# A change to a kernel

A Trainium2 kernel in Tile for eight cores. Each change is traced through the code before it is run; then its result is given, and at the end why.

## The inputs

From the reference program:

~~~python
kernel_name = 'mk_adj_ffn_d1_adj_r2_0e735d'
~~~

The reference program's inputs, by name, type and shape, before any split over the cores:

~~~text
x: bfloat16 [32, 256, 128]
adj: bfloat16 [256, 256]
L0_gnn_Wg0: bfloat16 [128, 128]
L0_gnn_bg0: bfloat16 [128]
L0_gnn_Wg1: bfloat16 [128, 128]
L0_gnn_bg1: bfloat16 [128]
L0_gnn_Wih: bfloat16 [4, 512, 128]
L0_gnn_Whh: bfloat16 [4, 512, 128]
L0_gnn_bih: bfloat16 [4, 512]
L0_gnn_bhh: bfloat16 [4, 512]
L0_ffn_router_w: bfloat16 [32, 128]
L0_ffn_router_b: bfloat16 [32]
L0_ffn_W1: bfloat16 [32, 128, 32]
L0_ffn_b1: bfloat16 [32, 32]
L0_ffn_W2: bfloat16 [32, 32, 128]
L0_ffn_b2: bfloat16 [32, 128]
~~~

## The kernel

This version passes the check below.

~~~python
from concourse import mybir
import concourse.bass as bass
F = mybir.ActivationFunctionType
ALU = mybir.AluOpType
f32 = mybir.dt.float32
bf = mybir.dt.bfloat16
f16 = mybir.dt.float16
u32 = mybir.dt.uint32
EPS = 1e-5
BIG = 1e30
NB = 4
T = 256
D = 128
def input_shard_spec():
    return {"x": (("core_a", "core_b", "hbm"), None, None)}
def kernel(tc, ins, outs):
    nc = tc.nc
    v, a, g, pe = nc.vector, nc.scalar, nc.gpsimd, nc.tensor
    out = outs[0]
    P = "L0_gnn_"
    Q = "L0_ffn_"
    x = ins["x"]
    with (
        tc.tile_pool(name="const", bufs=1) as cp,
        tc.tile_pool(name="work", bufs=2) as wp,
        tc.tile_pool(name="psum", bufs=1, space=bass.MemoryType.PSUM) as pp,
        tc.tile_pool(name="psumg", bufs=1, space=bass.MemoryType.PSUM) as pg,
    ):
        def ps(n="ps", tag="ga", bufs=4, dt=f32):
            return pp.tile([128, 512 if dt == f32 else 1024], dt, tag=tag, name=n, bufs=bufs)
        rot = [0]
        def psw(n="pw", dt=f32):
            rot[0] ^= 1
            return ps(n, ("fs", "po")[rot[0]], 1, dt)
        def psg(b, n="gates"):
            return pg.tile([128, 512], f32, tag=f"g{b}", name=n, offset=2048 * b)
        def psg2(q, n="gates2"):
            return pg.tile([128, 4, 256], f32, tag=f"gg{q}", name=n, offset=4096 * q)
        def psh(n="pk", dt=f32):
            return ps(n, "fh", 2, dt)
        X = cp.tile([128, NB, 2, D], bf, name="X")
        X2 = cp.tile([128, 2, 4, D], bf, name="X2")
        adjn = cp.tile([128, 2, T], bf, name="adjn")
        Wg0 = cp.tile([128, D], bf, name="Wg0")
        Wg1 = cp.tile([128, D], bf, name="Wg1")
        bg0b = cp.tile([128, D], bf, name="bg0b")
        bg1b = cp.tile([128, D], bf, name="bg1b")
        Wih = cp.tile([128, 4, 4, D], bf, name="Wih")
        Whh = cp.tile([128, 3, 4, D], bf, name="Whh")
        BT = cp.tile([128, 4, D], bf, name="BT")
        rw = cp.tile([32, D], bf, name="rw")
        rbb = cp.tile([128, 32], bf, name="rbb")
        W1 = cp.tile([128, 32, 32], bf, name="W1")
        W2 = cp.tile([128, 8, D], bf, name="W2")
        E = cp.tile([128, 32, 32], bf, name="E")
        B2 = cp.tile([128, D], bf, name="B2")
        identb = cp.tile([128, 128], bf, name="identb")
        identh = cp.tile([128, 128], f16, name="identh")
        J = cp.tile([128, 128], bf, name="J")
        ones = cp.tile([128, 128], bf, name="ones")
        half = cp.tile([128, 2], f32, name="half")
        iota = cp.tile([128, 32], f32, name="iota")
        warm = cp.tile([128, 1], f32, name="warm")
        wz = cp.tile([128, 512], bf, name="wz")
        xv = x.rearrange("b (p t) d -> p b t d", t=2)
        wihv = ins[P + "Wih"].rearrange("s (p r) h -> p s r h", r=4)
        whhv = ins[P + "Whh"][1:4].rearrange("s (p r) h -> p s r h", r=4)
        def ld(dst, src_):
            nc.sync.dma_start(out=dst, in_=src_)
        ld(X[:, 0:1], xv[:, 0:1])
        a.dma_start(out=adjn[:], in_=ins["adj"][:, :].rearrange("(c p) s -> p c s", p=128))
        ld(X[:, 1:2], xv[:, 1:2])
        ld(X[:, 2:4], xv[:, 2:4])
        v.memset(ones[:], 1.0)
        v.memset(half[:, 0:1], 0.5)
        v.memset(half[:, 1:2], -0.5)
        v.memset(wz[:], 0.0)
        a.activation(warm[:], half[:, 0:1], F.Sigmoid)
        g.affine_select(identb[:], ones[:], pattern=[[1, 128]], compare_op=ALU.is_equal, fill=0.0, base=0, channel_multiplier=-1)
        v.memset(BT[:], 0.0)
        ld(Wg0[:], ins[P + "Wg0"][:, :])
        ld(bg0b[:], ins[P + "bg0"][None, :].to_broadcast([128, D]))
        ld(Wg1[:], ins[P + "Wg1"][:, :])
        ld(bg1b[:], ins[P + "bg1"][None, :].to_broadcast([128, D]))
        ld(Wih[:, 0:1], wihv[:, 0:1])
        ld(BT[0:128:32, :, :], ins[P + "bih"].rearrange("s (q h) -> q s h", q=4))
        ld(BT[1:128:32, :, :], ins[P + "bhh"].rearrange("s (q h) -> q s h", q=4))
        ld(Wih[:, 1:2], wihv[:, 1:2])
        ld(Whh[:, 0:1], whhv[:, 0:1])
        ld(Wih[:, 2:4], wihv[:, 2:4])
        ld(Whh[:, 1:3], whhv[:, 1:3])
        ld(W1[:], ins[Q + "W1"].rearrange("e d j -> d e j"))
        ld(rw[:], ins[Q + "router_w"][:, :])
        ld(rbb[:], ins[Q + "router_b"][None, :].to_broadcast([128, 32]))
        ld(X2[:], x.rearrange("(q b) (w r) d -> (b w) q r d", q=2, r=4))
        ld(W2[:], ins[Q + "W2"].rearrange("e j d -> (e j) d").rearrange("(k p) d -> p k d", p=128))
        slot_q = [1, 0, 3, 2]
        IND = {}
        def mkind(N):
            IND[N] = cp.tile([128, 4 * N], bf, name=f"ind{N}")
            g.memset(IND[N][:], 0.0)
            for s_ in range(4):
                q = slot_q[s_]
                r_ = g.memset(IND[N][32 * q:32 * q + 32, s_ * N:(s_ + 1) * N], 1.0)
            return r_
        XN = cp.tile([128, NB, 2, D], f16, name="XN")
        adjT = cp.tile([128, 2, T], bf, name="adjT")
        RS = cp.tile([128, T], f16, name="RS")
        JWg0 = cp.tile([128, D], f16, name="JWg0")
        WihT = cp.tile([128, 4, 4, D], bf, name="WihT")
        WhhT = cp.tile([128, 3, 4, D], bf, name="WhhT")
        HG = cp.tile([128, NB, T], f16, name="HG")
        marks = {}
        sts = [cp.tile([128, 2, 6], f32, name=f"st{b}") for b in range(NB)]
        mvs = [cp.tile([128, 2, 2], f32, name=f"mv{b}") for b in range(NB)]
        ves = [cp.tile([128, 2], f32, name=f"ve{b}") for b in range(NB)]
        rss = [cp.tile([128, 2], f32, name=f"rs{b}") for b in range(NB)]
        zs = [cp.tile([128, T], f16, name=f"zs{b}") for b in range(NB)]
        h1s = [cp.tile([128, T], f16, name=f"h1s{b}") for b in range(NB)]
        us = [cp.tile([128, 2, D], f16, name=f"us{b}") for b in range(NB)]
        pt_ = {}
        def wtrans(src_, dst, s, eng, mk=None):
            if mk is not None:
                with tc.issue_after(mk["pe"].ins), tc.issue_after(mk["v"].ins):
                    return wtrans(src_, dst, s, eng)
            pw = psw("pw", bf)
            for r in range(4):
                pe.transpose(pw[:, r * D:(r + 1) * D], src_[:, s, r, :], identb[:])
            o = dst[:, s].rearrange("k q (h r) -> k q h r", r=4)
            i = pw[:, 0:4 * D].rearrange("k (r q h) -> k q h r", r=4, q=4)
            if eng is a:
                a.activation(o, i, F.Copy)
            else:
                v.tensor_copy(o, i)
        def stats(b):
            for t in range(2):
                v.bn_stats(out=sts[b][:, t, :], in_=X[:, b, t, :])
            for t in range(2):
                v.bn_aggr(out=mvs[b][:, t, :], in_=sts[b][:, t, :])
            v.tensor_scalar(out=ves[b][:], in0=mvs[b][:, :, 1], scalar1=EPS, scalar2=None, op0=ALU.add)
            return g.tensor_tensor(out=rss[b][:], in0=ves[b][:], in1=half[:, 1:2].to_broadcast([128, 2]), op=ALU.pow)
        def xnorm(b, eng):
            for t in range(2):
                if eng is a:
                    a.activation(XN[:, b, t, :], X[:, b, t, :], F.Copy, scale=rss[b][:, t:t + 1])
                else:
                    v.tensor_scalar(out=XN[:, b, t, :], in0=X[:, b, t, :], scalar1=rss[b][:, t:t + 1], scalar2=None, op0=ALU.mult)
        def evac(eng, o, i, relu=False):
            if eng is a:
                return a.activation(o, i, F.Relu if relu else F.Copy)
            if relu:
                return v.tensor_scalar(out=o, in0=i, scalar1=0.0, scalar2=None, op0=ALU.max)
            return v.tensor_copy(o, i)
        def fill(o):
            pe.matmul(o, lhsT=ones[:], rhs=wz[:, 0:o.shape[-1]], start=True, stop=True)
        def zmm(b, n):
            z = pt_["z", b] = psh("z")
            for _ in range(n):
                fill(z[:, 256:512])
            for t in range(2):
                pe.matmul(z[:, 0:T], lhsT=XN[:, b, t, :], rhs=adjT[:, t, :], start=(t == 0), stop=(t == 1))
        def h1a(b):
            h1 = pt_["h1", b] = psg(b, "h1")
            pe.matmul(h1[:, 0:T], lhsT=bg0b[:], rhs=RS[:], start=True, stop=False)
        def h1b(b):
            pe.matmul(pt_["h1", b][:, 0:T], lhsT=JWg0[:], rhs=zs[b][:], start=False, stop=True)
        def umm(b):
            u = pt_["u", b] = psh("u")
            for t in range(2):
                pe.matmul(u[:, t * D:(t + 1) * D], lhsT=h1s[b][:, t::2], rhs=Wg1[:], start=True, stop=True)
        def h2a(b):
            h2 = pt_["h2", b] = psg(b, "h2")
            pe.matmul(h2[:, 0:T], lhsT=bg1b[:], rhs=RS[:], start=True, stop=False)
        def h2b(b):
            for t in range(2):
                marks["pe"] = pe.matmul(pt_["h2", b][:, 0:T], lhsT=us[b][:, t, :], rhs=adjT[:, t, :], start=False, stop=(t == 1))
        def ez(b, eng):
            evac(eng, zs[b][:], pt_["z", b][:, 0:T])
        def eh1(b, eng):
            evac(eng, h1s[b][:], pt_["h1", b][:, 0:T], True)
        def eu(b, eng):
            marks["v" if eng is v else "a"] = evac(eng, us[b][:], pt_["u", b][:, 0:2 * D].rearrange("p (t d) -> p t d", t=2))
        def eh2(b, eng):
            marks["v" if eng is v else "a"] = evac(eng, HG[:, b, :], pt_["h2", b][:, 0:T], True)
        ET = mybir.EngineType
        with tc.manual_schedule(engines={ET.PE, ET.DVE, ET.Activation, ET.Pool}):
            wps = psw("wps")
            for i in range(5):
                fill(wps[:])
            stats(0)
            v.tensor_scalar(out=J[:], in0=identb[:], scalar1=1.0 / 128, scalar2=None, op0=ALU.subtract)
            pt = psw("pt_adj", bf)
            for t in range(2):
                for c in range(2):
                    pe.transpose(pt[:, t * T + c * 128:t * T + c * 128 + 128], adjn[:, c, t::2], identb[:])
            a.activation(adjT[:], pt[:, 0:2 * T].rearrange("p (t s) -> p t s", t=2), F.Copy)
            stats(1)
            mkind(128)
            wps = psw("wps2")
            fill(wps[:])
            pj = psw("pj")
            pe.matmul(pj[:, 0:D], lhsT=J[:], rhs=Wg0[:], start=True, stop=True)
            prs = psw("prs")
            for t in range(2):
                pe.matmul(prs[:, 0:T], lhsT=ones[:], rhs=adjT[:, t, :], start=(t == 0), stop=(t == 1))
            a.activation(RS[:], prs[:, 0:T], F.Copy, scale=1.0 / 128)
            a.activation(JWg0[:], pj[:, 0:D], F.Copy)
            xnorm(0, v)
            stats(2)
            zmm(0, 0)
            xnorm(1, v)
            pow_ = stats(3)
            h1a(0)
            ez(0, a)
            zmm(1, 2)
            h1b(0)
            xnorm(2, v)
            xnorm(3, v)
            eh1(0, a)
            ez(1, a)
            h1a(1)
            umm(0)
            h1b(1)
            h2a(0)
            eu(0, a)
            zmm(2, 1)
            wtrans(Wih, WihT, 0, v)
            h2b(0)
            ez(2, v)
            eh1(1, a)
            umm(1)
            h2a(1)
            h1a(2)
            eh2(0, a)
            h1b(2)
            zmm(3, 0)
            eu(1, a)
            eh1(2, v)
            h2b(1)
            ez(3, v)
            umm(2)
            h2a(2)
            h1a(3)
            eh2(1, a)
            h1b(3)
            eu(2, v)
            h2b(2)
            eh1(3, v)
            umm(3)
            h2a(3)
            eh2(2, v)
            eu(3, v)
            h2b(3)
            eh2(3, v)
        v.tensor_copy(identh[:], identb[:])
        hP = [cp.tile([128, 2 * T], f16, name=f"hP{q}") for q in range(2)]
        h4 = [cp.tile([128, 128], f16, name=f"h4_{q}") for q in range(2)]
        Cst, Hst, cnt = {}, {}, {}
        def lstm_step(b, p, N, nw, xin, hout, first, last, ck, alt=False):
            nm = f"{b}_{p}{cnt.setdefault((b, p), 0)}"
            cnt[b, p] += 1
            off = 1 if first else 0
            pt = psh("gates") if alt else psg(b)
            pe.matmul(pt[:, 0:(4 - off) * N], lhsT=BT[:, p - 1, :], rhs=IND[N][:, off * N:4 * N], start=True, stop=False)
            for s in range(off, 4):
                o = (s - off) * N
                marks["pe"] = pe.matmul(pt[:, o:o + nw], lhsT=WihT[:, p - 1, slot_q[s], :], rhs=xin, start=False, stop=first and s == 3)
            if not first:
                for s in range(4):
                    o = s * N
                    marks["pe"] = pe.matmul(pt[:, o:o + nw], lhsT=WhhT[:, p - 2, slot_q[s], :], rhs=Hst[ck][:, 0:nw], start=False, stop=s == 3)
            S = wp.tile([128, 3 * 128], f16, tag=f"S{b}", name="S" + nm)
            if first:
                CG = wp.tile([128, 2 * 128], f16, tag=f"CG{b}", name="CG")
            else:
                CG = Cst[ck]
            a.activation(CG[:, N:2 * N], pt[:, (3 - off) * N:(4 - off) * N], F.Tanh)
            a.activation(S[:, off * N:3 * N], pt[:, 0:(3 - off) * N], F.Sigmoid)
            cn = wp.tile([128, 2 * 128], f16, tag=f"CG{b}", name="c" + nm)
            if first:
                marks["v"] = v.tensor_tensor(out=cn[:, 0:N], in0=S[:, N:2 * N], in1=CG[:, N:2 * N], op=ALU.mult)
            else:
                pr_ = wp.tile([128, 2 * 128], f16, tag=f"pr{b}", name="pr" + nm)
                v.tensor_tensor(out=pr_[:, 0:2 * N], in0=S[:, 0:2 * N], in1=CG[:, 0:2 * N], op=ALU.mult)
                marks["v"] = v.tensor_tensor(out=cn[:, 0:N], in0=pr_[:, 0:N], in1=pr_[:, N:2 * N], op=ALU.add)
            tcn = wp.tile([128, 128], f16, tag=f"tc{b}", name="tc" + nm)
            a.activation(tcn[:, 0:N], cn[:, 0:N], F.Tanh)
            if last:
                v.tensor_tensor(out=hout, in0=S[:, 2 * N:2 * N + nw], in1=tcn[:, 0:nw], op=ALU.mult)
            else:
                hs = wp.tile([128, 128], f16, tag=f"hs{b}", name="hs" + nm)
                v.tensor_tensor(out=hs[:, 0:N], in0=S[:, 2 * N:3 * N], in1=tcn[:, 0:N], op=ALU.mult)
                Hst[ck] = hs
                Cst[ck] = cn
        def pair_step(q, p, t):
            first, last = t == 0, t == p - 1
            N = 170 if p == 3 else 128
            nm = f"{q}p_{p}{t}"
            off = 1 if first else 0
            hv = hP[q][:].rearrange("h (b n) -> h b n", b=2)
            nw = 256 // p
            hv = hv[:, :, 0:nw * p].rearrange("h b (w p) -> h p b w", p=p)
            xin = hv[:, t]
            hout = h4[q][:] if p == 4 else hv[:, p - 1]
            b2 = lambda ap: ap.rearrange("h (b w) -> h b w", b=2)
            if p == 3:
                gt = psg2(q)
                slots = [gt[:, s_, 0:N] for s_ in range(4)]
                banks = ((0, 1), (2, 3))
            else:
                gt = psg(2 * q + t % 2, "gates")[:].rearrange("p (s n) -> p s n", s=4)
                slots = [gt[:, s_, :] for s_ in range(4)]
                banks = ((0, 1, 2, 3),)
            for bk in banks:
                ss = [s_ for s_ in bk if s_ >= off]
                pe.matmul(gt[:, ss[0]:ss[-1] + 1, 0:N], lhsT=BT[:, p - 1, :], rhs=IND[N][:].rearrange("k (s n) -> k s n", s=4)[:, ss[0]:ss[-1] + 1, :], start=True, stop=False)
                for s_ in ss:
                    marks["pe"] = pe.matmul(b2(slots[s_]), lhsT=WihT[:, p - 1, slot_q[s_], :], rhs=xin, start=False, stop=first and s_ == ss[-1])
            if not first:
                for bk in reversed(banks):
                    for s_ in bk:
                        marks["pe"] = pe.matmul(slots[s_], lhsT=WhhT[:, p - 2, slot_q[s_], :], rhs=Hst[nmq(q)], start=False, stop=s_ == bk[-1])
            S = wp.tile([128, 3, N], f16, tag=f"SP{q}", name="S" + nm)
            if first:
                CG = wp.tile([128, 2 * N], f16, tag=f"CGP{q}", name="CG" + nm)
            else:
                CG = Cst[nmq(q)]
            a.activation(CG[:, N:2 * N], slots[3], F.Tanh)
            a.activation(S[:, off:3, :], gt[:, off:3, 0:N], F.Sigmoid)
            cn = wp.tile([128, 2 * N], f16, tag=f"CGP{q}", name="c" + nm)
            if first:
                marks["v"] = v.tensor_tensor(out=cn[:, 0:N], in0=S[:, 1, :], in1=CG[:, N:2 * N], op=ALU.mult)
            else:
                pr_ = wp.tile([128, 2 * N], f16, tag=f"prP{q}", name="pr" + nm)
                v.tensor_tensor(out=pr_[:], in0=S[:, 0:2, :].rearrange("p s n -> p (s n)"), in1=CG[:], op=ALU.mult)
                marks["v"] = v.tensor_tensor(out=cn[:, 0:N], in0=pr_[:, 0:N], in1=pr_[:, N:2 * N], op=ALU.add)
            tcn = wp.tile([128, N], f16, tag=f"tcP{q}", name="tc" + nm)
            a.activation(tcn[:], cn[:, 0:N], F.Tanh)
            if last:
                if p == 4:
                    v.tensor_tensor(out=hout, in0=S[:, 2, :], in1=tcn[:], op=ALU.mult)
                else:
                    v.tensor_tensor(out=hout, in0=b2(S[:, 2, :]), in1=b2(tcn[:]), op=ALU.mult)
            else:
                hs = wp.tile([128, N], f16, tag=f"hsP{q}", name="hs" + nm)
                v.tensor_tensor(out=hs[:], in0=S[:, 2, :], in1=tcn[:], op=ALU.mult)
                Hst[nmq(q)] = hs[:]
                Cst[nmq(q)] = cn
        def nmq(q):
            return ("pair", q)
        def both2(p, t):
            for q in range(2):
                pair_step(q, p, t)
        def hb(b):
            return hP[b // 2][:, (b % 2) * T:(b % 2 + 1) * T]
        def stage(q, p, N, nw, t):
            for b in (2 * q, 2 * q + 1):
                hv = hb(b)[:, 0:nw * p].rearrange("h (w p) -> h p w", p=p)
                last = t == p - 1
                ho = h4[q][:, (b % 2) * 64:(b % 2) * 64 + 64] if p == 4 else hv[:, p - 1, :]
                lstm_step(b, p, N, nw, hv[:, t, :], ho, t == 0, last, b)
        def stage1(q):
            for hf in range(2):
                for b in (2 * q, 2 * q + 1):
                    sl = slice(hf * 128, hf * 128 + 128)
                    lstm_step(b, 1, 128, 128, HG[:, b, sl], hb(b)[:, sl], True, True, b, alt=hf == 1)
        def both(p, N, nw, t):
            for q in range(2):
                stage(q, p, N, nw, t)
        for hf in range(2):
            for b in range(NB):
                sl = slice(hf * 128, hf * 128 + 128)
                lstm_step(b, 1, 128, 128, HG[:, b, sl], hb(b)[:, sl], True, True, b)
            if hf == 0:
                m0 = dict(marks)
        wtrans(Wih, WihT, 1, v, m0)
        wtrans(Whh, WhhT, 0, v, m0)
        with tc.issue_after(pow_.ins):
            mkind(170)
        both(2, 128, 128, 0)
        m1 = dict(marks)
        wtrans(Wih, WihT, 2, v, m1)
        both(2, 128, 128, 1)
        m1 = dict(marks)
        wtrans(Whh, WhhT, 1, v, m1)
        xT = [cp.tile([128, 4, 128], bf, name=f"xT{q}") for q in range(2)]
        Qts = [cp.tile([128, 4, 128], f16, name=f"Qt{q}") for q in range(2)]
        with tc.issue_after(pow_.ins):
            g.iota(iota[:], pattern=[[1, 32]], base=0, channel_multiplier=0, allow_small_or_imprecise_dtypes=True)
            g.memset(E[:], 0.0)
            g.memset(E[0:32], -BIG)
            g.memset(B2[:], 0.0)
            for q in range(2):
                g.memset(Qts[q][:], 0.0)
            nc.sync.dma_start(out=E[32:64], in_=ins[Q + "b1"][None, :, :].to_broadcast([32, 32, 32]))
            nc.sync.dma_start(out=B2[32:64], in_=ins[Q + "b2"][:, :])
            g.affine_select(E[0:32], E[0:32], pattern=[[1, 32], [0, 32]], compare_op=ALU.is_equal, fill=0.0, base=0, channel_multiplier=-1)
            g.affine_select(E[32:64], E[32:64], pattern=[[1, 32], [0, 32]], compare_op=ALU.is_equal, fill=0.0, base=0, channel_multiplier=-1)
        both2(3, 0)
        m2 = dict(marks)
        wtrans(Wih, WihT, 3, v, m2)
        with tc.issue_after(m2["pe"].ins), tc.issue_after(m2["v"].ins):
            for q in range(2):
                pxt = psh("pxt", bf)
                for r in range(4):
                    pe.transpose(pxt[:, r * 128:(r + 1) * 128], X2[:, q, r, :], identb[:])
                v.tensor_copy(xT[q][:], pxt[:, 0:512].rearrange("p (r n) -> p r n", r=4))
            W1c = cp.tile([128, 1024], bf, name="W1c")
            for i in range(2):
                pw1 = psh("pw1")
                pe.matmul(pw1[:], lhsT=J[:], rhs=W1[:].rearrange("p e j -> p (e j)")[:, i * 512:(i + 1) * 512], start=True, stop=True)
                a.activation(W1c[:, i * 512:(i + 1) * 512], pw1[:], F.Copy)
            RT = cp.tile([128, 32], bf, name="RT")
            Rc = cp.tile([128, 32], f16, name="Rc")
            prw = psw("prw", bf)
            pe.transpose(prw[:, 0:32], rw[:], identb[0:32, 0:32])
            v.tensor_copy(RT[:], prw[:, 0:32])
            prc = psw("prc")
            pe.matmul(prc[:, 0:32], lhsT=J[:], rhs=RT[:], start=True, stop=True)
            v.tensor_copy(Rc[:], prc[:, 0:32])
        both2(3, 1)
        m2 = dict(marks)
        wtrans(Whh, WhhT, 2, v, m2)
        both2(3, 2)
        every = [[cp.tile([128, 8, 2, D], bf, name=f"every{q}_{i}") for i in range(2)] for q in range(2)]
        ov = out.rearrange("(R q b) (w r) d -> q (b w) R r d", q=2, b=2, r=4)
        Ef = E[:].rearrange("p e j -> p (e j)")
        st_ = {}
        RR = ((0, 1), (2,), (3,))
        mines = {}
        with tc.collective(replica_groups=[list(range(8))], shared_outs=[e[:] for q in every for e in q], sems=6) as cc:
            def front(q, rr, pstag):
                nr, r0 = len(rr), rr[0]
                N = nr * 128
                n = f"_{q}{r0}"
                tail = nr == 1
                fs = ps("fs", pstag, 1) if isinstance(pstag, str) else psg(pstag, "fs")
                src_ = [h4[q][:] if r == 3 else hP[q][:, r::4] for r in rr]
                for i in range(nr):
                    pe.matmul(fs[:, i * 128:(i + 1) * 128], lhsT=src_[i], rhs=identh[:], start=True, stop=True)
                x1T = cp.tile([128, nr, 128], f16, name="x1T" + n)
                if tail:
                    v.tensor_tensor(out=x1T[:, 0, :], in0=xT[q][:, 3, :], in1=h4[q][:], op=ALU.add)
                else:
                    g.tensor_tensor(out=x1T[:], in0=xT[q][:, 0:nr, :], in1=hP[q][:].rearrange("h (n r) -> h r n", r=4)[:, 0:nr, :], op=ALU.add)
                x1 = cp.tile([128, nr, 128], f32, name="x1" + n)
                v.tensor_tensor(out=x1[:], in0=X2[:, q, r0:r0 + nr, :], in1=fs[:, 0:N].rearrange("p (r n) -> p r n", r=nr), op=ALU.add)
                st = cp.tile([128, nr, 6], f32, name="st" + n)
                mv = cp.tile([128, nr, 2], f32, name="mv" + n)
                ve = cp.tile([128, nr], f32, name="ve" + n)
                sd = cp.tile([128, nr], f32, name="sd" + n)
                rs = cp.tile([128, nr], f32, name="rs" + n)
                for i in range(nr):
                    v.bn_stats(out=st[:, i, :], in_=x1[:, i, :])
                for i in range(nr):
                    v.bn_aggr(out=mv[:, i, :], in_=st[:, i, :])
                v.tensor_scalar(out=ve[:], in0=mv[:, :, 1], scalar1=EPS, scalar2=None, op0=ALU.add)
                g.tensor_tensor(out=sd[:], in0=ve[:], in1=half[:, 0:1].to_broadcast([128, nr]), op=ALU.pow)
                pl = fs[:, 384:384 + 32 * nr]
                for i in range(nr):
                    pe.matmul(pl[:, i * 32:(i + 1) * 32], lhsT=x1T[:, i, :], rhs=Rc[:], start=True, stop=True)
                L = cp.tile([128, nr, 32], f32, name="L" + n)
                m8 = cp.tile([128, nr, 8], f32, name="m8" + n)
                i8 = cp.tile([128, nr, 8], u32, name="i8" + n)
                if tail:
                    v.scalar_tensor_tensor(out=L[:, 0, :], in0=rbb[:], scalar=sd[:, 0:1], in1=pl, op0=ALU.mult, op1=ALU.add)
                else:
                    v.tensor_tensor(out=L[:], in0=rbb[:][:, None, :].to_broadcast([128, nr, 32]), in1=sd[:][:, :, None].to_broadcast([128, nr, 32]), op=ALU.mult)
                    v.tensor_tensor(out=L[:], in0=L[:], in1=pl.rearrange("p (r e) -> p r e", r=nr), op=ALU.add)
                for i in range(nr):
                    v.max(m8[:, i, :], L[:, i, :])
                for i in range(nr):
                    v.max_index(i8[:, i, :], m8[:, i, :], L[:, i, :])
                Qt = Qts[q][:, r0:r0 + nr, :]
                v.tensor_tensor(out=Qt[:, :, 0:32], in0=iota[:][:, None, :].to_broadcast([128, nr, 32]), in1=i8[:, :, 0:1].to_broadcast([128, nr, 32]), op=ALU.not_equal)
                v.scalar_tensor_tensor(out=Qt[:, :, 32:64], in0=Qt[:, :, 0:32], scalar=0.0, in1=sd[:][:, :, None].to_broadcast([128, nr, 32]), op0=ALU.is_equal, op1=ALU.mult)
                v.reciprocal(rs[:], sd[:])
                for i in range(nr):
                    pe.matmul(fs[:, i * 128:(i + 1) * 128], lhsT=Qt[:, i, :], rhs=identh[:], start=True, stop=True)
                QT = cp.tile([128, nr, 128], f16, name="QT" + n)
                evac(a if tail else v, QT[:], fs[:, 0:N].rearrange("p (r n) -> p r n", r=nr))
                for i, r in enumerate(rr):
                    st_[q, r] = (x1[:, i, :], x1T[:, i, :], QT[:, i, :], rs[:, i:i + 1])
            def back(q, r, htags, potag):
                x1, x1T, QT, rs = st_[q, r]
                hm = wp.tile([128, 8, 128], bf, tag="hm", name=f"hm_{q}{r}", bufs=3)
                for j in range(2):
                    pk = psh("pk") if htags is None else psg(htags[j], "pk")
                    for k in range(4):
                        kk = 4 * j + k
                        pe.matmul(pk[:, k * 128:(k + 1) * 128], lhsT=W1c[:, kk * 128:(kk + 1) * 128], rhs=x1T, start=(k == 0), stop=False)
                    for k in range(4):
                        kk = 4 * j + k
                        pe.matmul(pk[:, k * 128:(k + 1) * 128], lhsT=Ef[:, kk * 128:(kk + 1) * 128], rhs=QT, start=False, stop=(k == 3))
                    evac((a, v)[j], hm[:, 4 * j:4 * j + 4, :], pk[:].rearrange("p (k n) -> p k n", k=4), True)
                po = ps("po", potag, 1)[:, 0:128]
                pe.matmul(po, lhsT=QT, rhs=B2[:], start=True, stop=False)
                for k in range(8):
                    pe.matmul(po, lhsT=hm[:, k, :], rhs=W2[:, k, :], start=False, stop=(k == 7))
                y = wp.tile([128, 128], f32, tag="y", name=f"y_{q}{r}")
                a.activation(y[:], po, F.Relu, scale=rs)
                i = (0, 0, 1, 2)[r]
                if (q, i) not in mines:
                    mines[q, i] = cp.tile([128, len(RR[i]), D], bf, name=f"mine{q}{i}")
                m = mines[q, i]
                v.tensor_tensor(out=m[:, r - RR[i][0], :], in0=x1, in1=y[:], op=ALU.add)
                if r == RR[i][-1]:
                    s = cc.sems[q * 3 + i]
                    ev = every[q][r // 2]
                    dst = ev[:] if i == 0 else ev[:, :, r - 2:r - 1, :]
                    inc = cc.remote_dma_broadcast_einops(dst, m[:], remote_sem=s, repeat="R p r f -> S p R r f")
                    cc.wait_inc(s, inc, acquire=[dst])
                if r in (1, 3):
                    nc.sync.dma_start(out=ov[q][:, :, r - 1:r + 1, :], in_=every[q][r // 2][:])
            front(0, (0, 1, 2), "fs")
            both2(4, 0)
            front(1, (0, 1, 2), "fs")
            for t in range(1, 4):
                both2(4, t)
            front(0, (3,), 0)
            front(1, (3,), 2)
            back(0, 0, None, "po")
            back(0, 1, None, "po")
            back(0, 2, None, "po")
            back(0, 3, (1, 3), "fs")
            back(1, 0, None, "po")
            back(1, 1, (0, 2), "fs")
            back(1, 2, (1, 3), "po")
            back(1, 3, None, "fs")
~~~

## The check

Each version is built for the chip and then run in the instruction-level simulator with its race detector on. The run must end, and the outputs must be finite and agree with the reference within bounds. A version can fail by a data race, a semaphore race, a deadlock, NaN or inf, wrong values, a read of memory that it has not written, or a refusal by the build. The simulator fills memory that was never written with NaN and refuses most reads of bytes that still belong to an earlier tile. Tile gives a tile its slot at its first write; tiles of one tag take their slots in the order in which the code first writes them, while other ready work may be reordered; a deadlock over slots is found when the kernel is built.

## Change 1, to the kernel above

~~~diff
--- before.py
+++ after.py
@@ -63,8 +63,8 @@
         warm = cp.tile([128, 1], f32, name="warm")
         wz = cp.tile([128, 512], bf, name="wz")
         xv = x.rearrange("b (p t) d -> p b t d", t=2)
-        wihv = ins[P + "Wih"].rearrange("s (p r) h -> p s r h", r=4)
-        whhv = ins[P + "Whh"][1:4].rearrange("s (p r) h -> p s r h", r=4)
+        wihv = ins[P + "Wih"].rearrange("s (r p) h -> p s r h", r=4)
+        whhv = ins[P + "Whh"][1:4].rearrange("s (r p) h -> p s r h", r=4)
         def ld(dst, src_):
             nc.sync.dma_start(out=dst, in_=src_)
         ld(X[:, 0:1], xv[:, 0:1])
@@ -126,12 +126,9 @@
             pw = psw("pw", bf)
             for r in range(4):
                 pe.transpose(pw[:, r * D:(r + 1) * D], src_[:, s, r, :], identb[:])
-            o = dst[:, s].rearrange("k q (h r) -> k q h r", r=4)
-            i = pw[:, 0:4 * D].rearrange("k (r q h) -> k q h r", r=4, q=4)
-            if eng is a:
-                a.activation(o, i, F.Copy)
-            else:
-                v.tensor_copy(o, i)
+            evac(eng, dst[:, s].rearrange("k r n -> k (r n)"), pw[:, 0:4 * D])
+        def gw(wt, s, q):
+            return wt[:, s, q, :]
         def stats(b):
             for t in range(2):
                 v.bn_stats(out=sts[b][:, t, :], in_=X[:, b, t, :])
@@ -264,11 +261,11 @@
             pe.matmul(pt[:, 0:(4 - off) * N], lhsT=BT[:, p - 1, :], rhs=IND[N][:, off * N:4 * N], start=True, stop=False)
             for s in range(off, 4):
                 o = (s - off) * N
-                marks["pe"] = pe.matmul(pt[:, o:o + nw], lhsT=WihT[:, p - 1, slot_q[s], :], rhs=xin, start=False, stop=first and s == 3)
+                marks["pe"] = pe.matmul(pt[:, o:o + nw], lhsT=gw(WihT, p - 1, slot_q[s]), rhs=xin, start=False, stop=first and s == 3)
             if not first:
                 for s in range(4):
                     o = s * N
-                    marks["pe"] = pe.matmul(pt[:, o:o + nw], lhsT=WhhT[:, p - 2, slot_q[s], :], rhs=Hst[ck][:, 0:nw], start=False, stop=s == 3)
+                    marks["pe"] = pe.matmul(pt[:, o:o + nw], lhsT=gw(WhhT, p - 2, slot_q[s]), rhs=Hst[ck][:, 0:nw], start=False, stop=s == 3)
             S = wp.tile([128, 3 * 128], f16, tag=f"S{b}", name="S" + nm)
             if first:
                 CG = wp.tile([128, 2 * 128], f16, tag=f"CG{b}", name="CG")
@@ -315,11 +312,11 @@
                 ss = [s_ for s_ in bk if s_ >= off]
                 pe.matmul(gt[:, ss[0]:ss[-1] + 1, 0:N], lhsT=BT[:, p - 1, :], rhs=IND[N][:].rearrange("k (s n) -> k s n", s=4)[:, ss[0]:ss[-1] + 1, :], start=True, stop=False)
                 for s_ in ss:
-                    marks["pe"] = pe.matmul(b2(slots[s_]), lhsT=WihT[:, p - 1, slot_q[s_], :], rhs=xin, start=False, stop=first and s_ == ss[-1])
+                    marks["pe"] = pe.matmul(b2(slots[s_]), lhsT=gw(WihT, p - 1, slot_q[s_]), rhs=xin, start=False, stop=first and s_ == ss[-1])
             if not first:
                 for bk in reversed(banks):
                     for s_ in bk:
-                        marks["pe"] = pe.matmul(slots[s_], lhsT=WhhT[:, p - 2, slot_q[s_], :], rhs=Hst[nmq(q)], start=False, stop=s_ == bk[-1])
+                        marks["pe"] = pe.matmul(slots[s_], lhsT=gw(WhhT, p - 2, slot_q[s_]), rhs=Hst[nmq(q)], start=False, stop=s_ == bk[-1])
             S = wp.tile([128, 3, N], f16, tag=f"SP{q}", name="S" + nm)
             if first:
                 CG = wp.tile([128, 2 * N], f16, tag=f"CGP{q}", name="CG" + nm)
@@ -367,22 +364,23 @@
         def both(p, N, nw, t):
             for q in range(2):
                 stage(q, p, N, nw, t)
+        pm = []
         for hf in range(2):
             for b in range(NB):
                 sl = slice(hf * 128, hf * 128 + 128)
                 lstm_step(b, 1, 128, 128, HG[:, b, sl], hb(b)[:, sl], True, True, b)
-            if hf == 0:
-                m0 = dict(marks)
-        wtrans(Wih, WihT, 1, v, m0)
-        wtrans(Whh, WhhT, 0, v, m0)
+                pm.append(dict(marks))
+        both(2, 128, 128, 0)
+        pm.append(dict(marks))
+        wtrans(Wih, WihT, 1, v, pm[1])
+        wtrans(Whh, WhhT, 0, v, pm[3])
         with tc.issue_after(pow_.ins):
             mkind(170)
-        both(2, 128, 128, 0)
-        m1 = dict(marks)
-        wtrans(Wih, WihT, 2, v, m1)
         both(2, 128, 128, 1)
-        m1 = dict(marks)
-        wtrans(Whh, WhhT, 1, v, m1)
+        wtrans(Wih, WihT, 2, v, pm[5])
+        wtrans(Whh, WhhT, 1, v, pm[6])
+        wtrans(Wih, WihT, 3, v, pm[7])
+        wtrans(Whh, WhhT, 2, v, pm[7])
         xT = [cp.tile([128, 4, 128], bf, name=f"xT{q}") for q in range(2)]
         Qts = [cp.tile([128, 4, 128], f16, name=f"Qt{q}") for q in range(2)]
         with tc.issue_after(pow_.ins):
@@ -396,10 +394,7 @@
             nc.sync.dma_start(out=B2[32:64], in_=ins[Q + "b2"][:, :])
             g.affine_select(E[0:32], E[0:32], pattern=[[1, 32], [0, 32]], compare_op=ALU.is_equal, fill=0.0, base=0, channel_multiplier=-1)
             g.affine_select(E[32:64], E[32:64], pattern=[[1, 32], [0, 32]], compare_op=ALU.is_equal, fill=0.0, base=0, channel_multiplier=-1)
-        both2(3, 0)
-        m2 = dict(marks)
-        wtrans(Wih, WihT, 3, v, m2)
-        with tc.issue_after(m2["pe"].ins), tc.issue_after(m2["v"].ins):
+        with tc.issue_after(pm[8]["pe"].ins), tc.issue_after(pm[8]["v"].ins):
             for q in range(2):
                 pxt = psh("pxt", bf)
                 for r in range(4):
@@ -409,7 +404,7 @@
             for i in range(2):
                 pw1 = psh("pw1")
                 pe.matmul(pw1[:], lhsT=J[:], rhs=W1[:].rearrange("p e j -> p (e j)")[:, i * 512:(i + 1) * 512], start=True, stop=True)
-                a.activation(W1c[:, i * 512:(i + 1) * 512], pw1[:], F.Copy)
+                v.tensor_copy(W1c[:, i * 512:(i + 1) * 512], pw1[:])
             RT = cp.tile([128, 32], bf, name="RT")
             Rc = cp.tile([128, 32], f16, name="Rc")
             prw = psw("prw", bf)
@@ -418,18 +413,17 @@
             prc = psw("prc")
             pe.matmul(prc[:, 0:32], lhsT=J[:], rhs=RT[:], start=True, stop=True)
             v.tensor_copy(Rc[:], prc[:, 0:32])
-        both2(3, 1)
-        m2 = dict(marks)
-        wtrans(Whh, WhhT, 2, v, m2)
-        both2(3, 2)
+        for t in range(3):
+            both2(3, t)
         every = [[cp.tile([128, 8, 2, D], bf, name=f"every{q}_{i}") for i in range(2)] for q in range(2)]
         ov = out.rearrange("(R q b) (w r) d -> q (b w) R r d", q=2, b=2, r=4)
         Ef = E[:].rearrange("p e j -> p (e j)")
-        st_ = {}
+        st_, hms = {}, {}
         RR = ((0, 1), (2,), (3,))
         mines = {}
         with tc.collective(replica_groups=[list(range(8))], shared_outs=[e[:] for q in every for e in q], sems=6) as cc:
-            def front(q, rr, pstag):
+            fr = {}
+            def f1(q, rr, pstag):
                 nr, r0 = len(rr), rr[0]
                 N = nr * 128
                 n = f"_{q}{r0}"
@@ -459,6 +453,13 @@
                 pl = fs[:, 384:384 + 32 * nr]
                 for i in range(nr):
                     pe.matmul(pl[:, i * 32:(i + 1) * 32], lhsT=x1T[:, i, :], rhs=Rc[:], start=True, stop=True)
+                fr[q, r0] = (fs, sd, rs, pl, x1, x1T)
+            def f2(q, rr):
+                nr, r0 = len(rr), rr[0]
+                N = nr * 128
+                n = f"_{q}{r0}"
+                tail = nr == 1
+                fs, sd, rs, pl, x1, x1T = fr[q, r0]
                 L = cp.tile([128, nr, 32], f32, name="L" + n)
                 m8 = cp.tile([128, nr, 8], f32, name="m8" + n)
                 i8 = cp.tile([128, nr, 8], u32, name="i8" + n)
@@ -475,15 +476,16 @@
                 v.tensor_tensor(out=Qt[:, :, 0:32], in0=iota[:][:, None, :].to_broadcast([128, nr, 32]), in1=i8[:, :, 0:1].to_broadcast([128, nr, 32]), op=ALU.not_equal)
                 v.scalar_tensor_tensor(out=Qt[:, :, 32:64], in0=Qt[:, :, 0:32], scalar=0.0, in1=sd[:][:, :, None].to_broadcast([128, nr, 32]), op0=ALU.is_equal, op1=ALU.mult)
                 v.reciprocal(rs[:], sd[:])
-                for i in range(nr):
-                    pe.matmul(fs[:, i * 128:(i + 1) * 128], lhsT=Qt[:, i, :], rhs=identh[:], start=True, stop=True)
+                fh_ = fs[:].bitcast(f16)
+                for i in range(nr):
+                    pe.transpose(fh_[:, i * 128:(i + 1) * 128], Qt[:, i, :], identh[:])
                 QT = cp.tile([128, nr, 128], f16, name="QT" + n)
-                evac(a if tail else v, QT[:], fs[:, 0:N].rearrange("p (r n) -> p r n", r=nr))
+                evac(a if tail else v, QT[:], fh_[:, 0:N].rearrange("p (r n) -> p r n", r=nr))
                 for i, r in enumerate(rr):
                     st_[q, r] = (x1[:, i, :], x1T[:, i, :], QT[:, i, :], rs[:, i:i + 1])
-            def back(q, r, htags, potag):
+            def hid(q, r, htags):
                 x1, x1T, QT, rs = st_[q, r]
-                hm = wp.tile([128, 8, 128], bf, tag="hm", name=f"hm_{q}{r}", bufs=3)
+                hm = hms[q, r] = wp.tile([128, 8, 128], bf, tag="hm", name=f"hm_{q}{r}", bufs=3)
                 for j in range(2):
                     pk = psh("pk") if htags is None else psg(htags[j], "pk")
                     for k in range(4):
@@ -493,7 +495,10 @@
                         kk = 4 * j + k
                         pe.matmul(pk[:, k * 128:(k + 1) * 128], lhsT=Ef[:, kk * 128:(kk + 1) * 128], rhs=QT, start=False, stop=(k == 3))
                     evac((a, v)[j], hm[:, 4 * j:4 * j + 4, :], pk[:].rearrange("p (k n) -> p k n", k=4), True)
-                po = ps("po", potag, 1)[:, 0:128]
+            def w2(q, r, potag):
+                x1, x1T, QT, rs = st_[q, r]
+                hm = hms[q, r]
+                po = (ps("po", potag, 1) if isinstance(potag, str) else psg(potag, "po"))[:, 0:128]
                 pe.matmul(po, lhsT=QT, rhs=B2[:], start=True, stop=False)
                 for k in range(8):
                     pe.matmul(po, lhsT=hm[:, k, :], rhs=W2[:, k, :], start=False, stop=(k == 7))
@@ -512,18 +517,32 @@
                     cc.wait_inc(s, inc, acquire=[dst])
                 if r in (1, 3):
                     nc.sync.dma_start(out=ov[q][:, :, r - 1:r + 1, :], in_=every[q][r // 2][:])
-            front(0, (0, 1, 2), "fs")
+            G = (0, 1, 2)
+            f1(0, G, "fs")
             both2(4, 0)
-            front(1, (0, 1, 2), "fs")
-            for t in range(1, 4):
-                both2(4, t)
-            front(0, (3,), 0)
-            front(1, (3,), 2)
-            back(0, 0, None, "po")
-            back(0, 1, None, "po")
-            back(0, 2, None, "po")
-            back(0, 3, (1, 3), "fs")
-            back(1, 0, None, "po")
-            back(1, 1, (0, 2), "fs")
-            back(1, 2, (1, 3), "po")
-            back(1, 3, None, "fs")
+            f2(0, G)
+            both2(4, 1)
+            f1(1, G, "fs")
+            both2(4, 2)
+            f2(1, G)
+            both2(4, 3)
+            for r in range(2):
+                hid(0, r, None)
+                w2(0, r, "po")
+            with tc.manual_schedule(engines={ET.PE}):
+                hid(0, 2, None)
+                f1(0, (3,), "fs")
+                hid(1, 0, (1, 3))
+                w2(0, 2, "po")
+                f1(1, (3,), 0)
+                hid(1, 1, None)
+                f2(0, (3,))
+                w2(1, 0, 2)
+                hid(1, 2, (1, 3))
+                f2(1, (3,))
+                w2(1, 1, "po")
+                hid(0, 3, None)
+                w2(1, 2, 2)
+                hid(1, 3, (1, 3))
+                w2(0, 3, "po")
+                w2(1, 3, 2)
~~~

### Trace

1. The diff, in order.
 - `wihv`/`whhv`: rows regrouped from `(p r)` to `(r p)`; feeds `Wih`, `Whh`.
 - `wtrans`: the permuting copy becomes a flat `evac` of `pw[:, 0:4 * D]` (PSUM tags "fs"/"po"); new `gw`.
 - `lstm_step`, `pair_step`: weight slices go through `gw`.
 - Middle of the kernel: `pm` list, `both(2, 128, 128, 0)` moved, most `wtrans` calls moved, anchors become `pm[...]`.
 - The `pxt`/`W1c`/`Rc` block moves before `both2(3, 0)`; `W1c` copies go to VectorE.
 - `front` splits into `f1`/`f2` through `fr`; the `Qt` transposes become `pe.transpose` into `fh_`, an f16 view of `fs`.
 - `back` splits into `hid`/`w2` through `hms`; `po` may use a `psg` bank.
 - The tail has a new order, with a manual PE schedule.

2. Weight layout. Old: partition p, index r held row 4p+r, and the copy `"k (r q h) -> k q h r"` put row q*128+4h+r at gate q, column 4h+r. New: partition p, index r holds row r*128+p. Each `pe.transpose(pw[:, r * D:(r + 1) * D], ...)` gives columns r*128+p, and the flat copy puts them at `dst[:, s]` gate r, column p. For row 300 the old gives gate 2, column 44; the new gives r=2, p=44. These agree. `Whh` has the same form over s 0..2.

3. `evac` is defined below `wtrans` but before the first call, inside the manual block. With `eng` = v it is `v.tensor_copy` from bf16 PSUM to bf16 SBUF, 512 elements on both sides. VectorE may read PSUM in any dtype, so the operands are legal. `gw(wt, s, q)` returns `wt[:, s, q, :]`, the same slice as before.

4. Moved calls: who writes each `WihT`/`WhhT` slice before its first read? `wtrans(Wih, WihT, 0, v)` is in the manual block and serves p=1: `gw(WihT, 0, ...)`. The eight p=1 steps (hf 0..1, b 0..3) append `pm[0]`..`pm[7]`, and read slice 0 only. That much is sound.

5. The next line is `both(2, 128, 128, 0)`. By hand: `both` calls `stage(0, 2, 128, 128, 0)`, which calls `lstm_step(0, 2, 128, 128, hv[:, 0, :], ..., True, False, 0)`. There p=2, off=1, and s=1,2,3 issue `lhsT=gw(WihT, p - 1, slot_q[s])`, that is `WihT[:, 1, 0, :]`, `WihT[:, 1, 3, :]`, `WihT[:, 1, 2, :]`. Then b=1, 2 and 3 read the same slices.

6. Has anything written `WihT[:, 1]` by then? The only writer of that slice is `wtrans(Wih, WihT, 1, v, pm[1])`, and it now comes after `both(2, 128, 128, 0)` and after `pm.append`. In the version before, that call stood above `both(2, 128, 128, 0)`. No other line names `WihT` as a destination.

7. Can the scheduler lift the transposes and copy ahead, as the early anchor `pm[1]` suggests? `tc.issue_after` only adds lower bounds: the instructions come no earlier than `pm[1]`. Dependencies follow the order in which the code traces accesses. A matmul reading `WihT[:, 1]` traced first, then a copy writing it, is write-after-read, so the copy must wait for the twelve reading matmuls. The transposes into `pw` may run early, but the copy may not. The reads therefore meet unwritten bytes on every schedule.

8. Do those bytes hold anything? `WihT` is a `const` tile with its own name, bufs=1, and it has its slot from the s=0 write. Slice 1 covers bytes 1024..2047 of each partition's 4096, and the s=0 copy writes 0..1023. Slice 1 is untouched SBUF, which the simulator fills with NaN. The first matmul at s=1 reads it as the stationary operand. If the read itself were let through, `pt`, then `CG`, `S` and `hP` would become NaN.

9. Other slices. `WhhT[:, 0]` is written by `wtrans(Whh, WhhT, 0, v, pm[3])` before `both(2, 128, 128, 1)`. Slices `WihT` 2 and 3 and `WhhT` 1 and 2 are written before `for t in range(3): both2(3, t)`. `IND[170]` comes from `mkind(170)` before p=3; `IND[128]` was made earlier. The reads at p=2, t=1 of `WihT[:, 1]` follow its write. Only the p=2, t=0 reads precede theirs. `pm` indices reach 8, and nine entries exist.

10. `pxt` block: `X2`, `rw`, `W1`, `J` are loaded or made earlier, and `xT`, `W1c`, `Rc` are written before `f1` and `hid`. The `W1c` copy now reads fp32 PSUM on VectorE, which is legal.

11. `f2`: `fh_` is `fs[:].bitcast(f16)`, 1024 columns. Transposes write at most 384 f16 columns, bytes 0..767. The logits `pl` start at fp32 column 384, byte 1536, so data do not overlap. The Trainium skill says a 2-byte transpose fills whole words pairwise; 128 contiguous columns make aligned pairs. The earlier `fs` data were read by the `x1` add, traced first. Output and input are both f16.

12. Tail slots. `hm` has bufs=3 and first writes run (0,0),(0,1),(0,2),(1,0),(1,1),(1,2),(0,3),(1,3). The fourth reuses (0,0), whose `w2` came before. The fifth needs (0,1), also done. The sixth needs (0,2), whose `w2(0, 2, "po")` precedes. The seventh needs (1,0), after `w2(1, 0, 2)`; the eighth needs (1,1), after `w2(1, 1, "po")`. No cycle on the PE queue here.

13. Tail banks: `f1(0, (3,), "fs")` holds "fs" until `f2(0, (3,))`, with no other "fs" request between. `f1(1, (3,), 0)` holds g0 until `f2(1, (3,))`; `hid` uses g1 and g3, `w2` uses g2. Nothing clashes.

14. Ranking. The one fault found is the read of `WihT[:, 1]` in `both(2, 128, 128, 0)`, issued before its only writer and held there by write-after-read. It is certain on every schedule. The forecast is a read of never-written memory; the NaN fill makes a NaN report the nearest alternative, but that is the consequence, later than the read.

Verdict before the run: it reads memory that it has not written, or goes out of bounds (chance of passing: 3 in 100).

### Result

The version read memory that it had not written, or went out of bounds.

~~~text
concourse.bass_interp.WorkerFailure: Worker process crashed during simulation: 1 (exit code 1), 2 (exit code 1), 3 (exit code 1), 4 (exit code 1), 5 (exit code 1), 6 (exit code 1), 7 (exit code 1), 8 (exit code 1)
Worker 1 raised RuntimeError: Attempt to read data for sbuf tensor WihT_161 (id: 34) accessed memory that's uninitialized
(The other workers' errors are in this exception's `raised`, and on stderr.)
~~~

## Trying a fix

Step 6 found this fault, and steps 7 and 8 hold with it: the tensor `WihT_161` (id 34) named by Worker 1 is `WihT`, whose slice 1 `both(2, 128, 128, 0)` reads before `wtrans(Wih, WihT, 1, v, pm[1])` is traced. All eight workers crashed.

~~~diff
--- before.py
+++ after.py
@@ -371,7 +371,7 @@
                 lstm_step(b, 1, 128, 128, HG[:, b, sl], hb(b)[:, sl], True, True, b)
                 pm.append(dict(marks))
+        wtrans(Wih, WihT, 1, v, pm[1])
         both(2, 128, 128, 0)
         pm.append(dict(marks))
-        wtrans(Wih, WihT, 1, v, pm[1])
         wtrans(Whh, WhhT, 0, v, pm[3])
         with tc.issue_after(pow_.ins):
~~~

With the write traced first, the twelve stationary reads at p=2, t=0 wait for the copy into slice 1. `pm[1]` already exists there, and `pm[8]` still marks the end of that step. The order of `psw` calls and the SBUF and PSUM totals do not change. The remaining slices are written before their reads. The risk is a fault in the reordered tail, which the crash may have hidden; the banks and `hm` slots recounted there leave none visible. Chance of passing: 88 in 100.

The patched version passed the check.

The run confirms that the patched order builds, ends without a race and agrees with the reference; it was not run on a chip. The patch cures the fault: the step-0 reads of p=2 now wait for the write they need. It takes back only the move of that one call below `both(2, 128, 128, 0)`; its anchor `pm[1]` and the rest of the change stay. Any place after `pm[1]` exists and above that `both` call would also supply the order.

## Why change 1 failed

Tile takes a dependency in the order in which the code traces the accesses, and an `issue_after` anchor adds a lower bound to it. Before the change, the write with anchor `m0` stood above `both(2, 128, 128, 0)`, and that protected the reads.

On a chip (not run) the same matmuls would take whatever bytes lay in SBUF as gate weights for step 0 of p=2, so the values could not be relied on.

The trace in hindsight. The forecast was right. Steps 5 to 7 decided it. Step 7's count of "the twelve reading matmuls" stands on recount: b = 0..3 times s = 1..3 at t=0. Step 6 ends "No other line names `WihT` as a destination", which is false as worded: the `wtrans` calls for s = 0, 2 and 3 also write `WihT`. None of them writes slice 1, so the step's conclusion holds. Step 8 left open whether the read is refused or NaN spreads; the message settles that the read is refused. The tail order, the `fh_` transposes and the flat weight layout, judged sound in steps 2 and 11 to 13, are kept in the patched version, which passed.

To carry over. When preparation calls are moved below the compute step that uses them, and an early anchor is meant to let them run ahead, check for each range of bytes that they prepare that its write is traced before its first read; an `issue_after` anchor only delays and never reverses that order.
